# A change to a kernel

A Trainium2 kernel in raw Bass. Each change is traced through the code before it is run; then its result is given, and at the end why.

## The inputs

From the reference program:

~~~python
kernel_name = 'mk_xattn_ffn_d4_seqx_r8_7b8e86'
~~~

The reference program's inputs, by name, type and shape:

~~~text
x: float32 [16, 128, 128]
ctx_1024: float32 [16, 128, 128]
mask_Bx1xSxS2_bf0: bool [16, 1, 128, 128]
L0_xattn_Wq: float32 [128, 512]
L0_xattn_Wk: float32 [128, 512]
L0_xattn_Wv: float32 [128, 512]
L0_xattn_Wo: float32 [512, 128]
L0_xattn_bo: float32 [128]
L0_ffn_gate_w: float32 [8, 128]
L0_ffn_wg: float32 [8, 64, 128]
L0_ffn_wu: float32 [8, 64, 128]
L0_ffn_wd: float32 [8, 128, 64]
L0_ffn_sg: float32 [64, 128]
L0_ffn_su: float32 [64, 128]
L0_ffn_sd: float32 [128, 64]
L1_xattn_wq: float32 [128, 128]
L1_xattn_bq: float32 [128]
L1_xattn_wk: float32 [128, 128]
L1_xattn_bk: float32 [128]
L1_xattn_wv: float32 [128, 128]
L1_xattn_bv: float32 [128]
L1_ffn_gate_w: float32 [512, 128]
L1_ffn_up_w: float32 [512, 128]
L1_ffn_down_w: float32 [128, 512]
L1_ffn_s_in: float32 [1]
L1_ffn_s_in_down: float32 [1]
L2_xattn_w_q: float32 [128, 128]
L2_xattn_b_q: float32 [128]
L2_xattn_w_k: float32 [128, 128]
L2_xattn_b_k: float32 [128]
L2_xattn_w_v: float32 [128, 128]
L2_xattn_b_v: float32 [128]
L2_xattn_w_o: float32 [128, 128]
L2_xattn_b_o: float32 [128]
L2_ffn_weight: float32 [128, 128]
L2_ffn_bias: float32 [128]
L3_xattn_Wq: float32 [8, 128, 16]
L3_xattn_bq: float32 [8, 16]
L3_xattn_Wk: float32 [8, 128, 16]
L3_xattn_bk: float32 [8, 16]
L3_xattn_Wv: float32 [8, 128, 16]
L3_xattn_bv: float32 [8, 16]
L3_xattn_Wo: float32 [128, 128]
L3_ffn_w1: float32 [512, 128]
L3_ffn_b1: float32 [512]
L3_ffn_w2: float32 [128, 512]
L3_ffn_b2: float32 [128]
~~~

## The kernel

This version passes the check below. Parts that the changes do not touch are left out, as marked.

~~~python
from contextlib import ExitStack
import concourse.bass as bass
from concourse import mybir
F32 = mybir.dt.float32
BF16 = mybir.dt.bfloat16
U8 = mybir.dt.uint8
U32 = mybir.dt.uint32
ALU = mybir.AluOpType
ACT = mybir.ActivationFunctionType
AX = mybir.AxisListType
B = 16
T = 128
D = 128
P = 128
SLOTS = 4
EARLY = 2
LN_EPS = 1e-5
# ... lines 18 to 22 left out
F1 = 512
UNIT = 4
BLK = 16
FP4_MAX, FP8_MAX = 6.0, 448.0
MASKED = 2.0 ** 100
RNE23 = 1.5 * 2.0 ** 23
# ... lines 29 to 41 left out
def build_kernel(nc, a, out, scratch_q, scratch_k):
    ctx = ExitStack()
    with ctx:
        def sb(name, shape, dt=F32):
            return ctx.enter_context(nc.sbuf_tensor(name, shape, dt))
        def sem(name):
            return ctx.enter_context(nc.semaphore(name))
        bank = [ctx.enter_context(nc.psum_tensor(f"bank{i}", [P, 512], F32)) for i in range(8)]
        bank_bf = [b[:, :].bitcast(BF16) for b in bank]
# ... lines 51 to 53 left out
        def keep(name, src, shape, dt=F32, group=later):
# ... lines 55 to 63 left out
        bias_rows = keep("bias_rows", a["bias_rows"].partition_broadcast(P), [P, 7, D], group=loads_products)
# ... lines 65 to 74 left out
        b31 = keep("b31", a["L3_ffn_b1"].partition_broadcast(P), [P, F1])
        s_ins = keep("s_ins", a["s_ins"].partition_broadcast(P), [P, 2])
        mask_u8 = keep("mask_u8", a["mask"].rearrange("b q k -> q b k"), [P, B, T], U8)
        BO0, BV1, BV2, BV3, BO2, BF2, B32 = range(7)
        x_sb = sb("x_sb", [P, B, D])
# ... lines 80 to 82 left out
        ident_bf = sb("ident_bf", [P, P], BF16)
# ... lines 84 to 86 left out
        half_neg = sb("half_neg", [P, 1])
        neg_one = sb("neg_one", [P, 1])
        rms_eps = sb("rms_eps", [P, 1])
        inv_f1 = sb("inv_f1", [P, 1])
# ... lines 91 to 94 left out
        w31_q = sb("w31_q", [P, F1], BF16)
        w32_q = sb("w32_q", [P, 4, D], BF16)
        w_stats = sb("w_stats", [P, 8])
        w_all = sb("w_all", [P, 8])
        w_scale = sb("w_scale", [P, 16])
        ctx_slot = sb("ctx_slot", [P, SLOTS, T])
        stats = sb("stats", [P, SLOTS, 16])
        xn = sb("xn", [P, SLOTS, D])
# ... lines 103 to 123 left out
        yq = sb("yq", [P, SLOTS, D], BF16)
        yq_t = sb("yq_t", [P, SLOTS, T], BF16)
        hq = sb("hq", [P, SLOTS, F1], BF16)
        hq_t = att[:, :, 0:F1 // 2].bitcast(BF16)
        hid = sb("hid", [P, SLOTS, 576])
        gated = sb("gated", [P, SLOTS, 576])
        q0, k0 = hid, gated
        hs_t = sb("hs_t", [F0, SLOTS, T])
        tmp_a = sb("tmp_a", [P, 4 * P])
        tmp_b = sb("tmp_b", [P, 4 * P])
        probs_q = (tmp_a, tmp_b)
# ... lines 135 to 140 stand in the diff
        dst4 = probs[:, :, :].rearrange("p s w -> p (s w)").bitcast(BF16).rearrange("p (a s w) -> p a s w", a=2, s=4)
        y4a, y4b = tmp_a, tmp_b
        NY, NH = 4 * D // BLK, 4 * F1 // BLK
        small4 = small[:, :, :, :].rearrange("p s i n -> p (s i n)")
        y_scales = [small4[:, i * NY:(i + 1) * NY] for i in range(4)]
        h_scales = [[small4[:, (1 + 4 * a + i) * NH:(2 + 4 * a + i) * NH] for i in range(4)] for a in range(2)]
        GROUP = 4
        stats8 = small[:, :, :, :].rearrange("p s i n -> p (s i n)")[:, 0:B * 16].rearrange("p (b i) -> p b i", i=16)
        maxima8 = small[:, :, :, :].rearrange("p s i n -> p (s i n)")[:, B * 16:B * 16 + B // GROUP]
        yq8 = probs[:, :, :].rearrange("p s w -> p (s w)").bitcast(BF16)[:, 0:B * D]
# ... lines 151 to 157 stand in the diff
        WQ, NQ = 3 * F1, 3 * F1 // BLK
        w4_src, w31, w32, w4_a, w4_b = [in_w[:, a * F1:b * F1] for a, b in ((0, 3), (3, 4), (4, 5), (5, 6), (6, 7))]
        later += [(w4_src[:, 0:2 * F1].rearrange("p (c n) -> p c n", n=D),
# ... lines 161 to 164 left out
        def on(k, s):
            return 0 <= k - s < B
        def wait(eng, s, value):
            if isinstance(value, int) and value <= 0:
                return
            eng.wait_ge(s, value)
        def pipeline(eng, step, last, first=0, early=None, after=0):
            for t in range(first, SLOTS):
                step(t, t, 0)
            with eng.Fori(0, B // SLOTS - 1) as i:
                for j in range(SLOTS):
                    step(i * SLOTS + (SLOTS + j), SLOTS + j, i + 1)
            for t in range(B, B + last):
                step(t, t, t // SLOTS)
                if early and 0 <= t - B - after < EARLY:
                    early(t - B - after, t - B - after, 0)
        loaded, loaded_later = sem("loaded"), sem("loaded_later")
        loaded_ln, loaded_products = sem("loaded_ln"), sem("loaded_products")
        ln_var, ln_rstd = sem("ln_var"), sem("ln_rstd")
        x_done = sem("x_done")
        n_loads, n_later, n_ln, n_products = len(loads), len(later), len(loads_ln), len(loads_products)
        def sems(prefix, names):
            return Semaphores(sem, prefix, names.split())
        slot_loaded = [sem(f"slot_loaded{i}") for i in range(SLOTS)]
        q_saved = [sem(f"q_saved{i}") for i in range(SLOTS)]
        k_saved = [sem(f"k_saved{i}") for i in range(SLOTS)]
        prep = sems("prep", "ones bf stats all scales quant tr_ps tr")
        S = [sems(f"l{i}", "q_ps q_h q_r parts s mx sh shT_ps shT ex "
                           "st p v av ot oq_ps att attT_ps attT o_ps xb") for i in range(4)]
        ln = sems("ln", "xn xnT_ps xnT")
# ... lines 195 to 211 stand in the diff
        def slot_count(layer, c):
            if layer == 0:
                return 16 * (c + 1)
# ... lines 215 to 223 left out
        def _(sp):
# ... lines 225 to 249 left out
            for layer in range(1, 4):
# ... lines 251 to 256 left out
                def stack_up(stack, s, scratch):
                    rows = 6 * d
# ... lines 259 to 282 left out
            sp.wait_ge(x_done, B * 8)
            sp.dma_start(out.rearrange("b t d -> t b d"), x_sb[:, :, :]).then_inc(loaded, 16)
            sp.wait_ge(loaded, 16 * (n_loads + 1))
        @block.tensor
        def _(pe):
            mm, tr = nc.tensor.matmul, nc.tensor.transpose
# ... lines 289 to 296 stand in the diff
                        pe.wait_ge(prep["tr"], g)
                    for c in range(4):
                        last = tr(bank_bf[6][:, c * P:(c + 1) * P], wq_nat[:, g, c, :], ident_bf[:, :])
                    last.then_inc(prep["tr_ps"], 1)
                pe.wait_ge(prep["tr"], 3)
# ... lines 302 to 316 left out
            def scores(sm, layer, n, s, v):
# ... lines 318 to 323 left out
                for j in range(UNIT):
                    for r in range(2):
                        rows, g = slice(64 * r, 64 * r + 6 * D1), v * UNIT + j
# ... lines 327 to 330 left out
            def scores_t(sm, layer, n, s, v):
# ... lines 332 to 337 left out
                for j in range(UNIT):
                    g = v * UNIT + j
                    for r in range(2):
                        rows = slice(64 * r, 64 * r + 6 * D1)
                        mm(bank[2 + r][:, j * T:(j + 1) * T], k_stack[rows, s, g, :], q_stack[rows, s, g, :],
                           start=layer == 1, stop=False, skip_group_check=True)
                    for r in range(2):
                        rows = slice(64 * r, 64 * r + 64)
# ... lines 346 to 540 left out
                def turn_inputs(g):
                    pe.wait_ge(f["yq"], g + 1)
                    wait(pe, f["yT"], g)
                    for j in range(GROUP):
                        last = tr(bank_bf[0][:, j * P:(j + 1) * P], yq[:, j, :], ident_bf[:, :])
                    last.then_inc(f["yT_ps"], 1)
# ... lines 547 to 552 left out
                def turn_hidden(g, j):
                    n = g * GROUP + j
                    pe.wait_ge(f["hh"], n + 1)
                    wait(pe, f["hT"], n - 1)
                    dst = bank_bf[(6, 1)[j % 2]]
                    for c in range(4):
                        last = tr(dst[:, c * P:(c + 1) * P], dst4[:, g % 2, j, c * P:(c + 1) * P], ident_bf[:, :])
                    last.then_inc(f["hT_ps"], 1)
                def down(g):
                    wait(pe, x_done, 3 * B + g * GROUP)
                    for j in range(GROUP):
                        pe.wait_ge(f["hT"], g * GROUP + j + 1)
                        for c in range(4):
                            last = mm(bank[7][:, j * D:(j + 1) * D], hq_t[:, j, c * P:(c + 1) * P], wd1_q[:, c, :],
                                      start=c == 0, stop=c == 3)
                    last.then_inc(f["o_ps"], 1)
# ... lines 569 to 630 left out
            def ffn2(early):
                f = F[2]
                def products(g):
                    pe.wait_ge(f["yT"], g + 1)
                    wait(pe, x_done, 5 * B + (g - 1) * GROUP)
                    for j in range(GROUP):
                        last = mm(bank[6 + g % 2][:, j * D:(j + 1) * D], yt8[:, g, j * T:(j + 1) * T], w2_q[:, :],
                                  start=True, stop=True)
                    last.then_inc(f["o_ps"], 1)
                for g in range(B // GROUP):
                    pe.wait_ge(f["xn"], g + 1)
                    wait(pe, f["yT"], g - 1)
                    for j in range(GROUP):
                        last = tr(bank_bf[g % 2][:, j * P:(j + 1) * P], yq8[:, g, j * D:(j + 1) * D], ident_bf[:, :])
                    last.then_inc(f["yT_ps"], 1)
                    if g:
                        products(g - 1)
# ... lines 648 to 680 stand in the diff
            pipeline(pe, attention_step(1), 4, first=EARLY)
# ... lines 682 to 689 stand in the diff
            def turned_weights():
                for g in range(3):
                    act.wait_ge(prep["tr_ps"], g + 1)
                    dst = wd1_q[:, :, :].rearrange("p c n -> p (c n)") if g == 2 else wgu1_q[:, g, :]
                    activation(dst, bank_bf[6][:, 0:F1], ACT.Copy).then_inc(prep["tr"], 1)
            def attention_step(layer):
                sm = S[layer]
                U = (H0 if layer in (0, 3) else H1) // UNIT
                d = {0: D0, 1: D1, 2: D1, 3: D3}[layer]
                def step(t, k, c):
# ... lines 700 to 814 left out
            def ffn1(early):
# ... lines 816 to 822 left out
                def hidden_turned(g, j):
                    act.wait_ge(f["hT_ps"], g * GROUP + j + 1)
                    wait(act, f["o_ps"], g)
                    activation(hq_t[:, j, :], bank_bf[(6, 1)[j % 2]][:, 0:F1], ACT.Copy).then_inc(f["hT"], 1)
# ... lines 827 to 830 left out
                def clip(g, h):
# ... lines 832 to 838 left out
                    for j in (2 * h, 2 * h + 1):
                        activation(dst4[:, g % 2, j, :], a4[:, j * F1:(j + 1) * F1], ACT.Identity,
                                   bias=act_c[:, 2:3]).then_inc(f["cl"], 1)
                def inputs_turned(g):
                    act.wait_ge(f["yT_ps"], g + 1)
                    activation(yq_t[:, :, :].rearrange("p s w -> p (s w)"), bank_bf[0][:, 0:GROUP * P], ACT.Copy
                               ).then_inc(f["yT"], 1)
# ... lines 846 to 868 left out
            def ffn0_step():
                f = F[0]
                def step(t, k, c):
                    s0, s1, s3 = k % SLOTS, (k - 1) % SLOTS, (k - 3) % SLOTS
                    if on(k, 3):
                        act.wait_ge(f["hT_ps"], t - 2)
                        activation(att_t[:, s3, :], bank[6][:, :], ACT.Copy).then_inc(f["hT"], 1)
                    if on(k, 1):
                        act.wait_ge(f["g_ps"], t)
                        activation(gated[:, s1, 0:F1], bank[2 + 2 * (s1 % 2)][:, :], ACT.Silu)
                        act.wait_ge(f["e"], 2 * t - 1)
                        activation(gated[:, s1, F1:F1 + F0], from_x[:, s1, 8:8 + F0], ACT.Silu).then_inc(f["sg"], 1)
                    if on(k, 0):
                        act.wait_ge(f["yT_ps"], t + 1)
                        wait(act, f["u_ps"], t - 3)
                        activation(xn_t[:, s0, :], bank[0][:, 0:P], ACT.Copy).then_inc(f["yT"], 1)
                return step
            def ffn2(early):
                f = F[2]
                for g in range(B // GROUP):
                    act.wait_ge(f["yT_ps"], g + 1)
# ... lines 890 to 912 stand in the diff
            pipeline(act, attention_step(1), 4, first=EARLY, early=ffn1_head, after=1)
# ... lines 914 to 921 stand in the diff
            nc.gpsimd.memset(ones[:, :], 1.0)
            nc.gpsimd.memset(shift[:, :, :], 0.0)
            nc.gpsimd.memset(half_neg[:, :], -0.5)
# ... lines 925 to 931 stand in the diff
            nc.gpsimd.memset(v1[:, :, :, D1:D1 + 1], 1.0)
            nc.gpsimd.memset(v2[:, :, :, D1:D1 + 1], 1.0).then_inc(prep["ones"], 1)
            pool.drain()
            def weight_stats():
                pool.wait_ge(prep["stats"], 1)
                nc.gpsimd.partition_all_reduce(w_all[:, 0:4], w_stats[:, 0:4], P, bass.bass_isa.ReduceOp.max)
                nc.gpsimd.partition_all_reduce(w_all[:, 4:6], w_stats[:, 4:6], P, bass.bass_isa.ReduceOp.add
                                               ).then_inc(prep["all"], 1)
            def rstd(half, t, k):
                s = k % SLOTS
                pool.wait_ge(ln_var, B * half + t + 1)
                tt(stats[:, s, 9:10], stats[:, s, 8:9], half_neg[:, :], ALU.pow).then_inc(ln_rstd, 1)
            def attention_step(layer):
                sm = S[layer]
                U = (H0 if layer in (0, 3) else H1) // UNIT
                def step(t, k, c):
                    s = k % SLOTS
                    def deviation(t, k):
# ... lines 950 to 957 left out
                        tt(stats[:, s, 10:11], stats[:, s, 10:11], stats[:, s, 9:10], ALU.mult).then_inc(ln_rstd, 1)
                    def residual():
                        sD = (k - 4) % SLOTS
                        pool.wait_ge(sm["att"], t - 3)
                        tt(x_sb[:, t - 4, :], att_t[:, sD, 0:D], x_sb[:, t - 4, :], ALU.add).then_inc(x_done, 1)
# ... lines 963 to 967 left out
                        return
                    if layer == 3 and k == 0:
# ... lines 970 to 976 stand in the diff
                            cp = nc.gpsimd.tensor_copy(
                                v3_slot[:, s, :, :, 0:D3].rearrange("p u j e -> p (u j) e"),
# ... lines 979 to 983 left out
                        cp.then_inc(sm["v"], 1)
                        if k % SLOTS != SLOTS - 1:
# ... lines 986 to 992 stand in the diff
                           ).then_inc(sm["parts"], 1)
                        if layer == 2:
                            pool.wait_ge(ln["xn"], layer * B + t + 1)
# ... lines 996 to 1002 stand in the diff
                           ).then_inc(L0x["kk_parts"], 1)
                    if layer == 0 and k == 2:
                        weight_stats()
                return step
            def rstd4(g):
                st = stats4_[:, g % 2, :, :]
                pool.wait_ge(ln_var, 3 * B + (g + 1) * GROUP)
# ... lines 1010 to 1012 left out
                tt(st[:, :, 10], st[:, :, 10], st[:, :, 9], ALU.mult).then_inc(ln_rstd, GROUP)
# ... lines 1014 to 1016 left out
            def ffn1(early):
                f = F[1]
                def scaled(g, j):
                    rs = h_scales[g % 2][3][:, j * F1 // BLK:(j + 1) * F1 // BLK]
                    tt(blocks(a4[:, j * F1:(j + 1) * F1], F1 // BLK), blocks(hid_src[:, j * F1:(j + 1) * F1], F1 // BLK),
                       per_block(rs, F1 // BLK), ALU.mult).then_inc(f["p1"], 1)
                def quantized(g, j):
                    sc = h_scales[g % 2][1][:, j * F1 // BLK:(j + 1) * F1 // BLK]
# ... lines 1025 to 1040 left out
            def ffn0_step():
                f = F[0]
                def step(t, k, c):
                    s1, s2 = (k - 1) % SLOTS, (k - 2) % SLOTS
                    if on(k, 0):
                        rstd(1, t, k)
                    if on(k, 1):
                        pool.wait_ge(f["e"], 2 * t)
                        tt(small[:, s1, 2, 0:E0], euler[:, :], small[:, s1, 1, 0:E0], ALU.pow).then_inc(f["pw"], 1)
                    if on(k, 2):
                        pool.wait_ge(f["h"], 2 * (t - 1))
                        experts = hid[:, s2, 0:F1].rearrange("p (e f) -> p e f", e=E0)
                        tt(experts, experts,
                           small[:, s2, 8, 0:E0].rearrange("p (e o) -> p e o", o=1).to_broadcast([P, E0, F0]),
                           ALU.mult).then_inc(f["hh"], 1)
                return step
            def ffn2(early):
                for g in range(B // GROUP):
# ... lines 1059 to 1094 stand in the diff
            pipeline(pool, attention_step(1), 4, first=EARLY, early=ffn1_head, after=1)
            rstd4(1)
# ... lines 1097 to 1104 stand in the diff
            reduce, copy = nc.vector.tensor_reduce, nc.vector.tensor_copy
            drain = nc.vector.drain
            def block_scales(src, n, tiles, gs, up):
                am, sc, ex, rs = tiles
                reduce(am, blocks(src, n), AX.X, ALU.max, apply_absolute_value=True)
# ... lines 1110 to 1150 left out
                dve.sem_inc(prep["bf"], 1)
# ... lines 1152 to 1160 left out
                dve.sem_inc(prep["stats"], 1)
# ... lines 1162 to 1202 left out
            def weights_8_and_ternary():
# ... lines 1204 to 1206 left out
                for src, dst, col in ((w31, w31_q[:, :], 14),
# ... lines 1208 to 1210 left out
                    ts(work_a, work_a, RNE23, 1.0, ALU.subtract, ALU.min)
                    drain()
                    last = ts(dst, work_a, -1.0, None, ALU.max)
                    drain()
                last.then_inc(prep["scales"], 1)
# ... lines 1216 to 1222 stand in the diff
                    wait(dve, ln["xn"], half // 2 * B + t - 3)
                nc.vector.bn_stats(stats[:, s, 0:6], x_sb[:, t, :])
                drain()
                nc.vector.bn_aggr(stats[:, s, 6:8], stats[:, s, 0:6])
                drain()
                ts(stats[:, s, 8:9], stats[:, s, 7:8], LN_EPS, None, ALU.add).then_inc(ln_var, 1)
            def normalize(half, t, k, dst):
                s = k % SLOTS
                dve.wait_ge(ln_rstd, B * half + t + 1)
                return ts(dst, x_sb[:, t, :], stats[:, s, 6:7], stats[:, s, 9:10], ALU.subtract, ALU.mult)
            def residual(t4, psum, s, scale=None, half=0):
                x = x_sb[:, t4, :]
                if scale is None:
                    tt(x, psum, x, ALU.add).then_inc(x_done, 1)
                else:
                    stt(x, psum, scale, x, ALU.mult, ALU.add).then_inc(x_done, 1)
            def attention_step(layer):
                sm = S[layer]
                H = H0 if layer in (0, 3) else H1
                U = H // UNIT
                def step(t, k, c):
# ... lines 1244 to 1407 left out
            def ffn1(early):
                f = F[1]
                def hidden(g):
                    wait(dve, f["p1"], g * GROUP)
                    for j in range(GROUP):
                        n = g * GROUP + j
                        dve.wait_ge(f["sg"], n + 1)
                        dve.wait_ge(f["u_ps"], n + 1)
                        stt(hid_src[:, j * F1:(j + 1) * F1], bank[3 + 2 * (j % 2)][:, :], w_scale[:, 6:7],
                            gated[:, j, 0:F1], ALU.mult, ALU.mult).then_inc(f["h"], 1)
                    drain()
                    wait(dve, f["hh"], (g - 1) * GROUP)
                    block_scales(hid_src, NH, h_scales[g % 2], w_scale[:, 1:2], gs_up[:, 1:2]).then_inc(f["sc"], 1)
# ... lines 1421 to 1426 left out
                def outputs(g):
                    x = x_sb[:, g * GROUP:(g + 1) * GROUP, :].rearrange("p b d -> p (b d)")
                    dve.wait_ge(f["o_ps"], g + 1)
                    stt(x, bank[7][:, :], w_scale[:, 7:8], x, ALU.mult, ALU.add).then_inc(x_done, GROUP)
# ... lines 1431 to 1446 left out
            def ffn0_step():
                f = F[0]
                def step(t, k, c):
                    s0, s1, s2, s3, s4 = [(k - i) % SLOTS for i in range(5)]
                    G1, G2 = on(k, 1), on(k, 2)
                    logits = from_x[:, s1, 0:E0]
                    low1, less1 = small[:, s1, 0, 0:1], small[:, s1, 1, 0:E0]
                    e2, probs2, best, first, both, weight = [small[:, s2, i, 0:E0] for i in (2, 3, 4, 6, 7, 8)]
                    total, index = small[:, s2, 0, 1:3], small[:, s2, 5, 0:E0]
# ... lines 1456 to 1462 stand in the diff
                        normalize(1, t, k, xn[:, s0, :]).then_inc(f["xn"], 1)
                    if G1:
                        dve.wait_ge(f["s_ps"], t)
                    if k == 1:
                        dve.wait_ge(L0x["kk_parts"], B)
                    if G1:
                        copy(from_x[:, s1, :], bank[1][:, 0:136]).then_inc(f["e"], 1)
                    if G2:
                        dve.wait_ge(f["pw"], t - 1)
# ... lines 1472 to 1504 left out
            def seqs(g):
# ... lines 1506 to 1527 left out
            def ffn2(early):
                f = F[2]
                groups = B // GROUP
                def quantized(g):
                    quantize8(flat(y2[:, seqs(g), :]), yq8[:, g, :], w_scale[:, 12:13]).then_inc(f["xn"], 1)
                def residuals(g):
                    x = x_sb[:, seqs(g), :]
                    dve.wait_ge(f["o_ps"], g + 1)
                    stt(flat(x), bank[6 + g % 2][:, :], w_scale[:, 11:12], flat(x), ALU.mult, ALU.add)
                    drain()
                    tt(x, x, bias_rows[:, BF2:BF2 + 1, :].to_broadcast([P, GROUP, D]), ALU.add).then_inc(x_done, GROUP)
                for g in range(EARLY, groups):
# ... lines 1540 to 1547 stand in the diff
                ts(w_scale[:, 11:12], w_all[:, 7:8], w_scale[:, 9:10], 1.0 / FP8_MAX, ALU.mult, ALU.mult)
                drain()
                ts(w_scale[:, 12:13], w_scale[:, 12:13], FP8_MAX, None, ALU.mult)
                drain()
                quantized(0)
                for g in range(groups):
                    drain()
                    if g + 1 < groups:
                        quantized(g + 1)
# ... lines 1557 to 1623 stand in the diff
    from concourse import mybir as mb
    from concourse.bass_utils import run_bass_kernel_spmd as run
# ... lines 1626 to 1677 left out
~~~

## The check

Each version is built for the chip and then run in the instruction-level simulator with its race detector on. The run must end, and the outputs must be finite and agree with the reference within bounds. A version can fail by a data race, a semaphore race, a deadlock, NaN or inf, wrong values, a read of memory that it has not written, or a refusal by the build. The simulator fills memory that was never written with NaN and refuses most reads of bytes that still belong to an earlier tile. The race detector takes semaphore waits and drains, with what follows from them, as order. Queue order serves between TensorE's matmuls and transposes, except in the row-tile case below; on another engine it does not order a compute instruction's write after an earlier compute instruction's read, whatever the distance. It also counts as data races, when nothing orders them, two engines on one PSUM bank and 32-partition quadrant, reads included; two matmuls from different row tiles of one tiling mode into one bank and quadrant; and two Pool instructions in which different Q7 cores both read or both write the same 16 partitions, the cores being counted from each operand's start partition. A wait on an engine's compute instruction covers its earlier compute instructions. Most reads of SBUF or PSUM bytes last written under another tensor's name are refused, padding included.

## Change 1, to the kernel above

~~~diff
--- before.py
+++ after.py
@@ -135,6 +135,9 @@
         small = sb("small", [P, SLOTS, 12, 32])
         top = sb("top", [P, SLOTS, 8], U32)
         from_x = resid[:, :, :, :].rearrange("p s l k -> p s (l k)")[:, :, 0:E0 + 2 * F0]
+        work3 = sb("work3", [P, 4, F1])
+        cols3 = sb("cols3", [P, 2, 8, 8])
+        w_inv3 = sb("w_inv3", [P, 8])
         hid_src = v0[:, :, :, :].rearrange("p s h d -> p (s h d)")[:, 0:4 * F1]
         a4 = att_t[:, :, :].rearrange("p s w -> p (s w)")
         b4 = hid[:, :, :].rearrange("p s w -> p (s w)")[:, 0:2 * F1].bitcast(BF16)
@@ -151,7 +154,7 @@
         yq8 = yq8.rearrange("p (g w) -> p g w", w=GROUP * D)
         yt8 = hq_t
         gs_up = sb("gs_up", [P, 2])
-        act_c = sb("act_c", [P, 4])
+        act_c = sb("act_c", [P, 5])
         stats4_ = sb("stats4", [P, 2, 4, 16])
         y2 = v1[:, :, :, :].rearrange("p b h d -> p (b h d)")[:, 0:B * D].rearrange("p (b d) -> p b d", d=D)
         in_w = stacks_sb[:, :, :, :, :].rearrange("p a s h k -> p (a s h k)").bitcast(F32)
@@ -195,17 +198,16 @@
         L0x = sems("l0x", "k_ps k v_ps v vv_ps vv kk_ps kk_h kk_r kk_parts")
         F = [sems(f"f{i}", "xn yT_ps yT g_ps u_ps s_ps sg h hh hT_ps hT hs o_ps "
                            "e pw fx yq sc p1 b r cl") for i in range(4)]
-        gate = {e: sem(f"gate_{e}") for e in ("dve", "act", "pool", "pe")}
-        S2L = sems("f2x", "amax all")
+        gate = sem("gate")
         def blocks(ap, n):
             return ap.rearrange("p (n b) -> p n b", b=BLK)
         def per_block(ap, n):
             return ap.rearrange("p (n o) -> p n o", o=1).to_broadcast([P, n, BLK])
-        def held(eng, name, s, value):
+        def held(eng, s, value):
             if isinstance(value, int) and value <= 0:
                 return
             eng.wait_ge(s, value)
-            eng.sem_inc(gate[name], 1)
+            eng.sem_inc(gate, 1)
         Q_SAVES = len(TERMS)
         K_SAVES = 3 * len(TERMS)
         PER_SEQ = (0, 16 * 4, 16 * 4, 16 * 2)
@@ -289,8 +291,7 @@
             pe.wait_ge(loaded_ln, 16 * n_ln)
             pe.wait_ge(prep["ones"], 1)
             def turn_weights():
-                pe.wait_ge(prep["bf"], 1)
-                pe.wait_ge(prep["quant"], 1)
+                pe.wait_ge(prep["bf"], 2)
                 pe.wait_ge(L0x["kk_r"], 3 * B)
                 for g in range(3):
                     if g >= 1:
@@ -648,33 +649,50 @@
                     if 0 <= g - 2 < EARLY:
                         early(g - 2, g - 2, 0)
                 products(B // GROUP - 1)
-            def ffn3_step():
+            def ffn3():
                 f = F[3]
-                def step(t, k, c):
-                    s1, s3 = (k - 1) % SLOTS, (k - 3) % SLOTS
-                    if k == 1:
-                        pe.wait_ge(S[3]["p"], 2 * B)
-                    if on(k, 1):
-                        pe.wait_ge(f["xn"], t)
-                        tr(bank_bf[0][:, 0:P], yq[:, s1, :], ident_bf[:, :]).then_inc(f["yT_ps"], 1)
-                    if on(k, 3):
-                        pe.wait_ge(f["hh"], t - 2)
-                        for j in range(4):
-                            last = tr(bank_bf[6][:, j * P:(j + 1) * P], hq[:, s3, j * P:(j + 1) * P], ident_bf[:, :])
-                        last.then_inc(f["hT_ps"], 1)
-                    if on(k, 1):
-                        pe.wait_ge(f["yT"], t)
-                        wait(pe, f["h"], t - 2)
-                        mm(bank[2 + s1 % 2][:, :], yq_t[:, s1, :], w31_q[:, :], start=True, stop=True
+                def turn_inputs(r):
+                    pe.wait_ge(f["yq"], r + 1)
+                    wait(pe, f["yT"], r)
+                    for j in range(GROUP):
+                        last = tr(bank_bf[0][:, j * P:(j + 1) * P], yq[:, j, :], ident_bf[:, :])
+                    last.then_inc(f["yT_ps"], 1)
+                def products(r):
+                    pe.wait_ge(f["yT"], r + 1)
+                    for j in range(GROUP):
+                        wait(pe, f["h"], (r - 1) * GROUP + j + 1)
+                        mm(bank[(1, 7, 2, 3)[j]][:, :], yq_t[:, j, :], w31_q[:, :], start=True, stop=True
                            ).then_inc(f["g_ps"], 1)
-                    if on(k, 3):
-                        pe.wait_ge(f["hT"], t - 2)
-                        wait(pe, x_done, 7 * B + t - 3)
-                        for j in range(4):
-                            last = mm(bank[7][:, 128:256], hq_t[:, s3, j * P:(j + 1) * P], w32_q[:, j, :],
-                                      start=j == 0, stop=j == 3)
-                        last.then_inc(f["o_ps"], 1)
-                return step
+                def turn_hidden(g, j):
+                    n = g * GROUP + j
+                    pe.wait_ge(f["hh"], 2 * g + j // 2 + 1)
+                    wait(pe, f["hT"], n - 1)
+                    for c in range(4):
+                        last = tr(bank_bf[(4, 6)[j % 2]][:, c * P:(c + 1) * P], hq[:, j, c * P:(c + 1) * P],
+                                  ident_bf[:, :])
+                    last.then_inc(f["hT_ps"], 1)
+                def down(g, j):
+                    pe.wait_ge(f["hT"], g * GROUP + j + 1)
+                    if j == 0:
+                        wait(pe, x_done, 7 * B + g * GROUP)
+                    for c in range(4):
+                        last = mm(bank[5][:, j * D:(j + 1) * D], hq_t[:, j, c * P:(c + 1) * P], w32_q[:, c, :],
+                                  start=c == 0, stop=c == 3)
+                    last.then_inc(f["o_ps"], 1)
+                turn_inputs(0)
+                pe.wait_ge(S[3]["p"], 2 * B)
+                pe.wait_ge(S[3]["ot"], B)
+                products(0)
+                for r in range(1, B // GROUP + 2):
+                    if r >= 2:
+                        for j in range(GROUP):
+                            turn_hidden(r - 2, j)
+                            if j:
+                                down(r - 2, j - 1)
+                        down(r - 2, GROUP - 1)
+                    if r < B // GROUP:
+                        turn_inputs(r)
+                        products(r)
             pipeline(pe, attention_step(0), 4, early=ffn0_step(), after=2)
             turn_weights()
             pipeline(pe, ffn0_step(), 4, first=EARLY, early=attention_step(1))
@@ -682,8 +700,8 @@
             ffn1(attention_step(2))
             pipeline(pe, attention_step(2), 4, first=EARLY)
             ffn2(attention_step(3))
-            pipeline(pe, attention_step(3), 4, first=EARLY, early=ffn3_step(), after=2)
-            pipeline(pe, ffn3_step(), 4, first=EARLY)
+            pipeline(pe, attention_step(3), 4, first=EARLY)
+            ffn3()
         @block.scalar
         def _(act):
             activation = nc.scalar.activation
@@ -890,23 +908,60 @@
                     activation(yt8[:, g, :], bank_bf[g % 2][:, 0:GROUP * T], ACT.Copy).then_inc(f["yT"], 1)
                     if 0 <= g - 2 < EARLY:
                         early(g - 2, g - 2, 0)
-            def ffn3_step():
+            def inputs3(r):
+                st = stats4_[:, r % 2, :, :]
+                act.wait_ge(ln_rstd, 7 * B + (r + 1) * GROUP)
+                wait(act, F[3]["yq"], r)
+                for j in range(GROUP):
+                    activation(xn[:, j, :], x_sb[:, r * GROUP + j, :], ACT.Identity, scale=st[:, j, 9:10],
+                               bias=st[:, j, 10:11]).then_inc(F[3]["xn"], 1)
+            def ffn3_head(e, k, c):
+                if e == EARLY - 1:
+                    inputs3(0)
+            def ffn3():
                 f = F[3]
-                def step(t, k, c):
-                    s1, s2, s3 = (k - 1) % SLOTS, (k - 2) % SLOTS, (k - 3) % SLOTS
-                    if on(k, 1):
-                        act.wait_ge(f["yT_ps"], t)
-                        activation(yq_t[:, s1, :], bank_bf[0][:, 0:P], ACT.Copy).then_inc(f["yT"], 1)
-                    if on(k, 3):
-                        act.wait_ge(f["hT_ps"], t - 2)
-                        activation(hq_t[:, s3, :], bank_bf[6][:, 0:F1], ACT.Copy).then_inc(f["hT"], 1)
-                    if on(k, 2):
-                        act.wait_ge(f["h"], t - 1)
-                        activation(hid[:, s2, 0:F1], gated[:, s2, 0:F1], ACT.Gelu)
+                def inputs_turned(r):
+                    act.wait_ge(f["yT_ps"], r + 1)
+                    wait(act, f["g_ps"], r * GROUP)
+                    activation(yq_t[:, :, :].rearrange("p s w -> p (s w)"), bank_bf[0][:, 0:GROUP * P], ACT.Copy
+                               ).then_inc(f["yT"], 1)
+                def gelu(g, j):
+                    n = g * GROUP + j
+                    act.wait_ge(f["h"], n + 1)
+                    activation(hid[:, j, 0:F1], gated[:, j, 0:F1], ACT.Gelu).then_inc(f["e"], 1)
+                def squares(g, j):
+                    activation(gated[:, j, 0:F1], hid[:, j, 0:F1], ACT.Square,
+                               accum_out=cols3[:, (g + 1) % 2, 6, j:j + 1]).then_inc(f["sg"], 1)
+                def scaled(g, j):
+                    if j == 0:
+                        act.wait_ge(f["sc"], g + 2)
+                        wait(act, f["hh"], 2 * g)
+                    activation(work3[:, j, :], hid[:, j, 0:F1], ACT.Identity, scale=cols3[:, (g + 1) % 2, 4, j:j + 1],
+                               bias=act_c[:, 4:5]).then_inc(f["p1"], 1)
+                def hidden_turned(g, j):
+                    act.wait_ge(f["hT_ps"], g * GROUP + j + 1)
+                    wait(act, f["o_ps"], (g - 1) * GROUP + j + 1)
+                    activation(hq_t[:, j, :], bank_bf[(4, 6)[j % 2]][:, 0:F1], ACT.Copy).then_inc(f["hT"], 1)
+                inputs_turned(0)
+                inputs3(1)
+                for r in range(1, B // GROUP + 2):
+                    for j in range(GROUP):
+                        if r >= 2:
+                            hidden_turned(r - 2, j)
+                        if r <= B // GROUP:
+                            gelu(r - 1, j)
+                    if r <= B // GROUP:
                         act.drain()
-                        activation(gated[:, s2, 0:F1], hid[:, s2, 0:F1], ACT.Square,
-                                   accum_out=stats[:, s2, 12:13]).then_inc(f["sg"], 1)
-                return step
+                        for j in range(GROUP):
+                            squares(r - 1, j)
+                        scaled(r - 1, 0)
+                        scaled(r - 1, 1)
+                        if r < B // GROUP:
+                            inputs_turned(r)
+                        scaled(r - 1, 2)
+                        scaled(r - 1, 3)
+                    if r + 1 < B // GROUP:
+                        inputs3(r + 1)
             pipeline(act, attention_step(0), 4, early=ffn0_step(), after=2)
             turned_weights()
             pipeline(act, ffn0_step(), 4, first=EARLY, early=attention_step(1))
@@ -914,8 +969,8 @@
             ffn1(attention_step(2))
             pipeline(act, attention_step(2), 4, first=EARLY)
             ffn2(attention_step(3))
-            pipeline(act, attention_step(3), 4, first=EARLY, early=ffn3_step(), after=2)
-            pipeline(act, ffn3_step(), 4, first=EARLY)
+            pipeline(act, attention_step(3), 4, first=EARLY, early=ffn3_head, after=1)
+            ffn3()
         @block.gpsimd
         def _(pool):
             tt = nc.gpsimd.tensor_tensor
@@ -925,7 +980,7 @@
             nc.gpsimd.memset(neg_one[:, :], -1.0)
             nc.gpsimd.memset(rms_eps[:, :], LN_EPS)
             nc.gpsimd.memset(inv_f1[:, :], 1.0 / F1)
-            for i, value in enumerate((FP4_MAX, 2 * FP4_MAX, -FP4_MAX, -1.0)):
+            for i, value in enumerate((FP4_MAX, 2 * FP4_MAX, -FP4_MAX, -1.0, RNE23)):
                 nc.gpsimd.memset(act_c[:, i:i + 1], value)
             nc.gpsimd.memset(euler[:, :], 2.718281828459045)
             nc.gpsimd.memset(v0[:, :, :, D0:D0 + 1], 1.0)
@@ -970,7 +1025,7 @@
                         nc.gpsimd.memset(v3_slot[:, :, :, :, D3:32], 0.0)
                         pool.drain()
                     if layer:
-                        held(pool, "pool", sm["av"], (t - 3) * U)
+                        held(pool, sm["av"], (t - 3) * U)
                         if layer == 2:
                             nc.gpsimd.tensor_copy(mask_bf[:, s, :], mask_u8[:, t, :])
                         if layer == 3:
@@ -986,7 +1041,7 @@
                             deviation(t + 1, k + 1)
                         if layer == 1 and on(k, 4):
                             residual()
-                        held(pool, "pool", sm["q_r"], t + 1)
+                        held(pool, sm["q_r"], t + 1)
                         nc.gpsimd.tensor_copy(q_parts[:, s, 1, :], resid[:, s, 0, :])
                         pool.drain()
                         tt(q_parts[:, s, 2, :], resid[:, s, 0, :], q_parts[:, s, 1, :], ALU.subtract
@@ -996,7 +1051,7 @@
                             tt(x_sb[:, t, :], x_sb[:, t, :], bias_rows[:, BO2, :], ALU.add).then_inc(sm["xb"], 1)
                     elif on(k, 1):
                         s = (k - 1) % SLOTS
-                        held(pool, "pool", L0x["kk_r"], 3 * t)
+                        held(pool, L0x["kk_r"], 3 * t)
                         nc.gpsimd.tensor_copy(k_parts[:, s, :, 1, :], resid[:, s, :, :])
                         pool.drain()
                         tt(k_parts[:, s, :, 2, :], resid[:, s, :, :], k_parts[:, s, :, 1, :], ALU.subtract
@@ -1059,36 +1114,51 @@
                     pool.wait_ge(ln_var, 5 * B + (g + 1) * GROUP)
                     tt(stats8[:, g * GROUP:(g + 1) * GROUP, 9], stats8[:, g * GROUP:(g + 1) * GROUP, 8],
                        half_neg[:, 0:1].to_broadcast([P, GROUP]), ALU.pow).then_inc(ln_rstd, GROUP)
-                pool.wait_ge(S2L["amax"], 1)
+                pool.wait_ge(prep["stats"], 2)
                 nc.gpsimd.partition_all_reduce(w_scale[:, 12:13], w_scale[:, 11:12], P,
-                                               bass.bass_isa.ReduceOp.max).then_inc(S2L["all"], 1)
+                                               bass.bass_isa.ReduceOp.max).then_inc(prep["all"], 1)
                 for t in range(EARLY):
                     early(t, t, 0)
-            def ffn3_step():
+            def deviations3(r):
+                st = stats4_[:, r % 2, :, :]
+                pool.wait_ge(ln_var, 7 * B + (r + 1) * GROUP)
+                tt(st[:, :, 10], st[:, :, 6], act_c[:, 3:4].to_broadcast([P, GROUP]), ALU.mult)
+                tt(st[:, :, 9], st[:, :, 8], half_neg[:, 0:1].to_broadcast([P, GROUP]), ALU.pow)
+                pool.drain()
+                tt(st[:, :, 10], st[:, :, 10], st[:, :, 9], ALU.mult).then_inc(ln_rstd, GROUP)
+                tt(st[:, :, 11], st[:, :, 7], st[:, :, 9], ALU.mult)
+                pool.drain()
+                tt(st[:, :, 11], st[:, :, 11], st[:, :, 9], ALU.mult)
+                pool.drain()
+                tt(st[:, :, 11], st[:, :, 11], rms_eps[:, :].to_broadcast([P, GROUP]), ALU.add)
+                pool.drain()
+                tt(cols3[:, r % 2, 1, 4:8], st[:, :, 11], half_neg[:, 0:1].to_broadcast([P, GROUP]), ALU.pow
+                   ).then_inc(F[3]["fx"], 1)
+            def ffn3_head(e, k, c):
+                if e == 0:
+                    deviations3(0)
+            def ffn3():
                 f = F[3]
-                def step(t, k, c):
-                    s0, s2 = k % SLOTS, (k - 2) % SLOTS
-                    def col(s, i):
-                        return stats[:, s, i:i + 1]
-                    if on(k, 0):
-                        rstd(7, t, k)
-                        pool.drain()
-                        tt(col(s0, 10), col(s0, 7), col(s0, 9), ALU.mult)
-                        tt(y2[:, t, :], x_sb[:, t, :], bias_rows[:, B32, :], ALU.add)
-                        pool.drain()
-                        tt(col(s0, 10), col(s0, 10), col(s0, 9), ALU.mult)
-                        pool.drain()
-                        tt(col(s0, 10), col(s0, 10), rms_eps[:, :], ALU.add)
-                        pool.drain()
-                        tt(col(s0, 11), col(s0, 10), half_neg[:, :], ALU.pow).then_inc(f["fx"], 1)
-                    if on(k, 2):
-                        pool.wait_ge(f["sg"], t - 1)
-                        tt(col(s2, 13), col(s2, 12), inv_f1[:, :], ALU.mult)
-                        pool.drain()
-                        tt(col(s2, 13), col(s2, 13), rms_eps[:, :], ALU.add)
-                        pool.drain()
-                        tt(col(s2, 14), col(s2, 13), half_neg[:, :], ALU.pow).then_inc(f["pw"], 1)
-                return step
+                def outputs_base(g):
+                    seqs = slice(g * GROUP, (g + 1) * GROUP)
+                    pool.wait_ge(ln_var, 7 * B + (g + 1) * GROUP)
+                    tt(y2[:, seqs, :], x_sb[:, seqs, :], bias_rows[:, B32:B32 + 1, :].to_broadcast([P, GROUP, D]),
+                       ALU.add)
+                def deviations_hidden(g):
+                    ss = cols3[:, (g + 1) % 2, 6, 0:4]
+                    pool.wait_ge(f["sg"], (g + 1) * GROUP)
+                    tt(ss, ss, inv_f1[:, :].to_broadcast([P, GROUP]), ALU.mult)
+                    pool.drain()
+                    tt(ss, ss, rms_eps[:, :].to_broadcast([P, GROUP]), ALU.add)
+                    pool.drain()
+                    tt(cols3[:, (g + 1) % 2, 1, 0:4], ss, half_neg[:, 0:1].to_broadcast([P, GROUP]), ALU.pow
+                       ).then_inc(f["pw"], 1)
+                deviations3(1)
+                for r in range(1, B // GROUP + 1):
+                    outputs_base(r - 1)
+                    deviations_hidden(r - 1)
+                    if r + 1 < B // GROUP:
+                        deviations3(r + 1)
             pipeline(pool, attention_step(0), 1)
             pool.wait_ge(L0x["vv"], 3 * B)
             pipeline(pool, ffn0_step(), 4, early=attention_step(1))
@@ -1097,8 +1167,8 @@
             ffn1(attention_step(2))
             pipeline(pool, attention_step(2), 0, first=EARLY)
             ffn2(attention_step(3))
-            pipeline(pool, attention_step(3), 0, first=EARLY)
-            pipeline(pool, ffn3_step(), 4)
+            pipeline(pool, attention_step(3), 2, first=EARLY, early=ffn3_head, after=1)
+            ffn3()
         @block.vector
         def _(dve):
             ts, tt, stt = nc.vector.tensor_scalar, nc.vector.tensor_tensor, nc.vector.scalar_tensor_tensor
@@ -1216,7 +1286,7 @@
             def ln_stats(half, t, k):
                 s = k % SLOTS
                 if half:
-                    held(dve, "dve", x_done, B * half + t + 1 - B)
+                    held(dve, x_done, B * half + t + 1 - B)
                 elif k == SLOTS:
                     dve.wait_ge(loaded, 16 * n_loads)
                 if half in (2, 4):
@@ -1456,7 +1526,7 @@
                     if on(k, 0):
                         ln_stats(1, t, k)
                     if on(k, 4):
-                        held(dve, "dve", f["o_ps"], t - 3)
+                        held(dve, f["o_ps"], t - 3)
                         residual(t - 4, bank[7][:, 128:256], s4)
                     if on(k, 0):
                         wait(dve, f["yT_ps"], t - 3)
@@ -1540,8 +1610,8 @@
                     ffn2_head(g, g, 0)
                 group_normalized(groups - 1)
                 drain()
-                reduce(w_scale[:, 11:12], maxima8, AX.X, ALU.max).then_inc(S2L["amax"], 1)
-                dve.wait_ge(S2L["all"], 1)
+                reduce(w_scale[:, 11:12], maxima8, AX.X, ALU.max).then_inc(prep["stats"], 1)
+                dve.wait_ge(prep["all"], 2)
                 ts(w_all[:, 7:8], w_scale[:, 12:13], 1e-12, None, ALU.max)
                 drain()
                 nc.vector.reciprocal(w_scale[:, 12:13], w_all[:, 7:8])
@@ -1557,67 +1627,106 @@
                     residuals(g)
                     if 0 <= g - 1 < EARLY:
                         early(g - 1, g - 1, 0)
-            def ffn3_step():
+            def stats3(r):
+                st = stats4_[:, r % 2, :, :]
+                dve.wait_ge(x_done, 6 * B + (r + 1) * GROUP)
+                wait(dve, F[3]["xn"], (r - 1) * GROUP)
+                wait(dve, F[3]["fx"], r - 1)
+                for j in range(GROUP):
+                    nc.vector.bn_stats(st[:, j, 0:6], x_sb[:, r * GROUP + j, :])
+                drain()
+                for j in range(GROUP):
+                    nc.vector.bn_aggr(st[:, j, 6:8], st[:, j, 0:6])
+                drain()
+                ts(st[:, :, 8], st[:, :, 7], LN_EPS, None, ALU.add).then_inc(ln_var, GROUP)
+            def scales3(r):
+                first, end = (0 if r else 4), (8 if r < B // GROUP else 4)
+                top, rms, scale, inverse, factor, unit = [cols3[:, r % 2, i, first:end] for i in range(6)]
+                if r < B // GROUP:
+                    dve.wait_ge(F[3]["xn"], (r + 1) * GROUP)
+                    reduce(cols3[:, r % 2, 0, 4:8], xn[:, :, :], AX.X, ALU.max, apply_absolute_value=True)
+                    dve.wait_ge(F[3]["fx"], r + 1)
+                if r:
+                    dve.wait_ge(F[3]["pw"], r)
+                drain()
+                tt(scale, top, rms, ALU.mult)
+                drain()
+                ts(scale, scale, 1e-5, None, ALU.max)
+                drain()
+                nc.vector.reciprocal(inverse, scale)
+                tt(unit, scale, w_inv3[:, first:end], ALU.mult)
+                drain()
+                last = stt(factor, inverse, 127.0, rms, ALU.mult, ALU.mult)
+                last.then_inc(F[3]["sc"], 1)
+            def round_inputs3(r):
+                drain()
+                for j in range(GROUP):
+                    ts(tmp_a[:, j * D:(j + 1) * D], xn[:, j, :], cols3[:, r % 2, 4, 4 + j:5 + j], RNE23,
+                       ALU.mult, ALU.add)
+                drain()
+                wait(dve, F[3]["yT_ps"], r)
+                ts(yq[:, :, :].rearrange("p s w -> p (s w)"), tmp_a[:, :], RNE23, 127.0, ALU.subtract, ALU.min
+                   ).then_inc(F[3]["yq"], 1)
+            def ffn3_head(e, k, c):
+                if e == 0:
+                    for i, col in ((0, 13), (4, 10)):
+                        ts(w_inv3[:, i:i + 4], w_scale[:, col:col + 1].to_broadcast([P, 4]), 1.0 / 127.0, None,
+                           ALU.mult)
+                    stats3(0)
+                else:
+                    scales3(0)
+                    round_inputs3(0)
+            def ffn3():
                 f = F[3]
-                def step(t, k, c):
-                    s0, s1, s2, s3, s4 = [(k - i) % SLOTS for i in range(5)]
-                    rows = []
-                    if on(k, 1):
-                        rows.append((xn[:, s1, :], stats[:, s1, 11:12], w_scale[:, 10:11], small[:, s1, 1, 0:8],
-                                     tmp_b[:, 0:D], yq[:, s1, :], "xn"))
-                    if on(k, 3):
-                        rows.append((hid[:, s3, 0:F1], stats[:, s3, 14:15], w_scale[:, 13:14], small[:, s3, 2, 0:8],
-                                     tmp_a[:, 0:F1], hq[:, s3, :], "hh"))
-                    if on(k, 0):
-                        ln_stats(7, t, k)
-                    if on(k, 4):
-                        held(dve, "dve", f["o_ps"], t - 3)
-                        stt(x_sb[:, t - 4, :], bank[7][:, 128:256], small[:, s4, 2, 0:1], y2[:, t - 4, :],
-                            ALU.mult, ALU.add).then_inc(x_done, 1)
-                    if on(k, 3):
-                        dve.wait_ge(f["sg"], t - 2)
-                        reduce(small[:, s3, 2, 2:3], hid[:, s3, 0:F1], AX.X, ALU.max, apply_absolute_value=True)
-                    drain()
-                    if on(k, 1):
-                        dve.wait_ge(f["fx"], t)
-                    if on(k, 3):
-                        dve.wait_ge(f["pw"], t - 2)
-                    for src, rms, w_inv, cols, work, dst, name in rows:
-                        ts(cols[:, 3:4], cols[:, 2:3], rms, 1e-5, ALU.mult, ALU.max)
-                    drain()
-                    for src, rms, w_inv, cols, work, dst, name in rows:
-                        nc.vector.reciprocal(cols[:, 4:5], cols[:, 3:4])
-                        ts(cols[:, 0:1], cols[:, 3:4], w_inv, 1.0 / 127.0, ALU.mult, ALU.mult)
-                    drain()
-                    for src, rms, w_inv, cols, work, dst, name in rows:
-                        ts(cols[:, 1:2], cols[:, 4:5], rms, 127.0, ALU.mult, ALU.mult)
-                    drain()
-                    for src, rms, w_inv, cols, work, dst, name in rows:
-                        ts(work, src, cols[:, 1:2], RNE23, ALU.mult, ALU.add)
-                    drain()
-                    for src, rms, w_inv, cols, work, dst, name in rows:
-                        ts(dst, work, RNE23, 127.0, ALU.subtract, ALU.min).then_inc(f[name], 1)
-                    if on(k, 2):
-                        dve.wait_ge(f["g_ps"], t - 1)
-                        stt(gated[:, s2, 0:F1], bank[2 + s2 % 2][:, :], small[:, s2, 1, 0:1], b31[:, :],
-                            ALU.mult, ALU.add).then_inc(f["h"], 1)
-                    if on(k, 0):
-                        normalize(7, t, k, xn[:, s0, :])
-                        drain()
-                        reduce(small[:, s0, 1, 2:3], xn[:, s0, :], AX.X, ALU.max, apply_absolute_value=True)
-                return step
+                def hidden(g, j):
+                    n = g * GROUP + j
+                    dve.wait_ge(f["g_ps"], n + 1)
+                    if g:
+                        dve.wait_ge(f["sg"], n - GROUP + 1)
+                    stt(gated[:, j, 0:F1], bank[(1, 7, 2, 3)[j]][:, :], cols3[:, g % 2, 5, 4 + j:5 + j], b31[:, :],
+                        ALU.mult, ALU.add).then_inc(f["h"], 1)
+                def maxima(g):
+                    dve.wait_ge(f["e"], (g + 1) * GROUP)
+                    reduce(cols3[:, (g + 1) % 2, 0, 0:4], hid[:, :, 0:F1], AX.X, ALU.max, apply_absolute_value=True)
+                def round_hidden(g, h):
+                    dve.wait_ge(f["p1"], g * GROUP + 2 * h + 2)
+                    wait(dve, f["hT_ps"], (g - 1) * GROUP + 2 * h + 2)
+                    ts(hq[:, 2 * h:2 * h + 2, :], work3[:, 2 * h:2 * h + 2, :], RNE23, 127.0, ALU.subtract, ALU.min
+                       ).then_inc(f["hh"], 1)
+                def outputs(g):
+                    dve.wait_ge(f["o_ps"], (g + 1) * GROUP)
+                    for j in range(GROUP):
+                        t = g * GROUP + j
+                        stt(x_sb[:, t, :], bank[5][:, j * D:(j + 1) * D], cols3[:, (g + 1) % 2, 5, j:j + 1],
+                            y2[:, t, :], ALU.mult, ALU.add).then_inc(x_done, 1)
+                stats3(1)
+                for r in range(1, B // GROUP + 2):
+                    if r <= B // GROUP:
+                        for j in range(GROUP):
+                            hidden(r - 1, j)
+                        if r + 1 < B // GROUP:
+                            stats3(r + 1)
+                        maxima(r - 1)
+                        scales3(r)
+                    if r < B // GROUP:
+                        round_inputs3(r)
+                    if r >= 2:
+                        outputs(r - 2)
+                    if r <= B // GROUP:
+                        round_hidden(r - 1, 0)
+                        round_hidden(r - 1, 1)
             dve.wait_ge(prep["ones"], 1)
             dve.wait_ge(loaded_ln, 16 * n_ln)
             pipeline(dve, attention_step(0), 4, early=ffn0_step(), after=2)
             drain()
-            dve.sem_inc(prep["quant"], 1)
+            dve.sem_inc(prep["bf"], 1)
             pipeline(dve, ffn0_step(), 4, first=EARLY, early=attention_step(1))
             pipeline(dve, attention_step(1), 4, first=EARLY, early=ffn1_head, after=1)
             ffn1(attention_step(2))
             pipeline(dve, attention_step(2), 4, first=EARLY, early=ffn2_head, after=1)
             ffn2(attention_step(3))
-            pipeline(dve, attention_step(3), 4, first=EARLY, early=ffn3_step(), after=2)
-            pipeline(dve, ffn3_step(), 4, first=EARLY)
+            pipeline(dve, attention_step(3), 4, first=EARLY, early=ffn3_head, after=1)
+            ffn3()
 def kernel(**inputs):
     import numpy as np
     import concourse.bacc as bacc
~~~

### Trace

1. The diff, in order.
 - New SBUF: `work3` (8192 B per partition), `cols3` (512 B), `w_inv3` (32 B). `act_c` grows to 5 columns, the fifth holding RNE23.
 - Semaphores: four `gate` become one, `held` loses its name argument, and `S2L` is removed.
 - `prep["quant"]` becomes a second `prep["bf"]`. `S2L` amax/all become a second `prep["stats"]`/`prep["all"]`.
 - PE: `ffn3_step` becomes a group-wise `ffn3` with banks 0, (1,7,2,3), (4,6) and 5, and no early part.
 - ACT: `inputs3`, the gelu/squares/scaled chain and `hidden_turned`.
 - Pool: `deviations3`, `outputs_base`, `deviations_hidden`. The layer-3 pipeline tail goes from 0 to 2, with a head.
 - DVE: `stats3`, `scales3`, `round_inputs3`, `hidden`, `maxima`, `round_hidden`, `outputs`, with a head at `after=1`.

2. Shared semaphores. Do Pool and DVE increments of `gate` meet a wait? No printed line waits on `gate`, so nothing can be satisfied ambiguously. `prep["bf"]` gets both increments from DVE, and PE waits for 2, so it needs both. `prep["stats"]` has DVE as its printed producer: Pool waits 1, then 2. `prep["all"]` is produced by Pool: DVE waits 2 only after sending the second stats increment. Closed.

3. Pool tail. `attention_step(3)` now runs k=16 and 17 on Pool. Would `held(pool, sm["q_r"], t + 1)` wait for 17? A `return` stands before that code, its condition left out. Layer 1 already runs k=16..19, so some such return exists; whether it covers layer 3 is not printed. At t=17, `t-B-after` is 0 and `deviations3(0)` runs.

4. Heads. DVE t=17: `stats3(0)` waits `x_done` 6B+4=100, then brings `ln_var` to 7B+4=116. Pool waits 116 and raises `ln_rstd` to 116 and `fx` to 1. ACT t=18: `inputs3(0)` waits 116, writes xn, `xn`=4. DVE t=18: `scales3(0)` waits xn 4 and fx 1, `sc`=1; `round_inputs3(0)` gives yq=1. No cycle.

5. Rounds for deadlock, r=1.
 - DVE `hidden(0,j)` needs `g_ps` j+1. PE `products(0)` needs yT 1. ACT `inputs_turned(0)` needs yT_ps 1.
 - DVE `stats3(2)` needs xn 4 and fx 1. `maxima(0)` needs e 4. `scales3(1)` needs xn 8, fx 2, pw 1.
 - Pool runs `deviations3(1)` first, then `outputs_base(0)`, then `deviations_hidden(0)` at sg 4. ACT ran `inputs3(1)` before the loop and reaches `squares` without sc. All are met.
 - `scaled(0,0)` needs sc 2. ACT sends p1=2 before `inputs_turned(1)`, which needs yq=2 through PE. DVE sends yq in `round_inputs3(1)` before it waits on p1. No circle.

6. r=2 and the last rounds.
 - PE `turn_hidden(0,2)` needs hh 2 and hT 1, and `down(0,0)` needs x_done 112. ACT's `hidden_turned(0,j)` is interleaved with `gelu(1,j)`, which needs h 5+j; DVE `hidden(1,j)` needs g_ps 5+j and sg j+1, present from round 1.
 - DVE `scales3(2)` needs xn 12, which `inputs3(2)` sent at the end of ACT's round 1. `outputs(0)` needs o_ps 4, from `hidden_turned(0,3)`.
 - r=3: `down(1,0)` needs x_done 116, given by `outputs(0)`.
 - r=4: `scales3(4)` takes columns 0:4 only and needs pw 4; Pool's last trip gives it.
 - r=5: `outputs(3)` brings x_done to 128, the final `B * 8`. Closed.

7. `cols3` by parity. `scales3(g)` writes unit 4:8 at g%2, read by `hidden(g)`. `scales3(g+1)` writes factor and unit 0:4 at (g+1)%2, read by `scaled(g)` and `outputs(g)`. Is an old value overwritten early? `scales3(3)` overwrites parity 1, last read by `outputs(0)` in DVE round 2, by `hidden(1)` in round 2 and by ACT `scaled(0)`, which `round_hidden(0,1)` awaited at p1 4. Drains lie between on DVE. Pool's `deviations3(r)` write to rms 4:8 follows ln_var from `stats3(r)`, issued after `scales3(r-2)` and its drains. Pool's rms 0:4 follows sg, which ACT sends after h, which DVE sends after `scales3(g-1)`. Column 6: ACT rewrites it only after sc, which implies pw of the earlier group. Closed.

8. Same-engine write after read on ACT: `gelu(1,j)` overwrites `hid` that `scaled(0,j)` read, and queue order does not count. DVE `round_hidden(0,1)` waits p1 4 before `hidden(1,j)` increments h, and ACT waits h, so the order exists. `squares` overwrites `gated` after `act.drain()`. `hidden(g,j)` waits sg (g-1)*4+j+1. `work3` is reused after hh 2g. Closed.

9. Other buffers.
 - `xn`: `inputs3(r)` waits yq r, after both DVE reads.
 - `stats4_`: `stats3(r)` waits xn (r-1)*4 and fx r-1, covering ACT and Pool readers of that parity.
 - `yq` waits yT_ps r, `yq_t` waits g_ps 4r.
 - `hq` waits hT_ps (g-1)*4+2h+2, `hq_t` waits o_ps (g-1)*4+j+1.
 - `tmp_a` is reused behind a drain.
 - `outputs_base(g)` reads x_sb that `outputs(g)` overwrites: DVE waited pw g+1, sent later by Pool, so it is covered. y2 is written before the same pw.

10. PSUM in steady state. Bank 0: PE waits yT r. Banks (1,7,2,3): PE waits h (r-1)*4+j+1. Banks 4/6: PE waits hT n-1, the transpose two back. Bank 5: PE waits x_done for all four of the previous group and DVE waits all four o_ps. The four column groups in bank 5 run one after another, so each `start` clears only bits of finished groups, by the Trainium skill's PSUM page.

11. PSUM at the attention tail. `turn_inputs(0)` waits only yq 1, sent after DVE step 18, and `products(0)` adds `S[3]["p"]` 32 and `S[3]["ot"]` 16. Its h waits are all ≤0. Could DVE's step-19 residual still read bank 7 or 1? Nothing printed orders `products(0)` after x_done 112. The bank of layer 3's output product is left out. Bank 5 does wait x_done 112, in `down`. No fault can be shown from the printed lines, but this is the weakest place. The same holds for `tmp_a`, which is also `probs_q`, written at DVE t=18: its attention uses are left out.

12. Values.
 - `w_inv3` takes column 13 for hidden and 10 for inputs, times 1/127, as the removed rows did.
 - The rms follows the same formula: var·rstd², plus eps, to the power -0.5.
 - ACT Identity computes scale·x+RNE23 with one rounding, by the Trainium skill's ScalarE page. The former DVE multiply then add may differ by an odd quantisation tie only.
 - Input normalisation is x·rstd − mean·rstd, equal up to rounding.

13. Legality. Pool touches only SBUF. Each new SBUF name is written before it is read: `cols3` tops by reduces, `w_inv3` in the head, `act_c` column 4 by the memset loop over five values. SBUF grows about 8.5 KiB and the total cannot be formed.

14. Weighing: waits, parities and final counts all close, and no certain fault is found. The riskiest new access is the first use of banks 1 and 7 in `products(0)`; if it failed, the result would be a bank race. The forecast is a pass.

Verdict before the run: it passes the check (chance of passing: 72 in 100).

### Result

The version passed the check. It also gave the right result on a Trainium2 chip.

## Why change 1 passed

A near version failed with a data race:

~~~text
PsumBankConflict: PSUM bank conflict (core 0): DVE READ(bank5) and the earlier PE WRITE(bank5) both use PSUM bank 5, partitions 0-31, and nothing orders them: the earlier instruction is PE instruction #4220 and engine DVE is only synchronized with PE instructions through #4212.
Prior Instruction I-4228 :  PE Matmult out=[dt.float32@bank5_set+384:[[512, 128], [1, 128]]] in=[dt.bfloat16@w32_q_set+384:[[512, 128], [1, 128]], dt.bfloat16@att_set+3456:[[4096, 128], [1, 128]]] start_tensor_calc=False stop_tensor_calc=True tile_size=(128, 128) tile_position=(0, 0)  update:S[f3_o_ps]++1
[cut]
~~~

From that version to this one:

~~~diff
--- before.py
+++ after.py
@@ -1695,7 +1695,7 @@
                        ).then_inc(f["hh"], 1)
                 def outputs(g):
+                    dve.wait_ge(f["o_ps"], (g + 1) * GROUP)
                     for j in range(GROUP):
                         t = g * GROUP + j
-                        dve.wait_ge(f["o_ps"], t + 1)
                         stt(x_sb[:, t, :], bank[5][:, j * D:(j + 1) * D], cols3[:, (g + 1) % 2, 5, j:j + 1],
                             y2[:, t, :], ALU.mult, ALU.add).then_inc(x_done, 1)
~~~

The place where the near version broke is bank 5. The four `down(g, j)` calls of a group write different columns of one bank: `bank[5][:, j * D:(j + 1) * D]`, all 128 partitions, hence the same quadrants. DVE `outputs(g)` reads those columns. Here it first runs `dve.wait_ge(f["o_ps"], (g + 1) * GROUP)`, so every PE write of the group is complete before the first read. In the other direction PE runs `wait(pe, x_done, 7 * B + g * GROUP)` at `j == 0`, so the next group starts only after all four reads of the last one.

The near version waited `dve.wait_ge(f["o_ps"], t + 1)` inside the loop. The read of column group j could then overlap the write of group j+1. The message names such a write: `bank5_set+384` is the j=3 column group, its semaphore is `f3_o_ps`, and DVE is synchronized only through PE #4212 while the write is #4220. Disjoint columns do not help. The rule, stated by the message and by the Trainium skill's PSUM page, is that two engines must be ordered per bank and 32-partition quadrant, reads included.

The trace in hindsight. The forecast was right. Step 10 decided it: it pairs the `x_done` wait with "DVE waits all four o_ps", the line whose absence failed the near version. It mentions the bank's `start` flags but does not say that a wait per column group would collide. Steps 3 and 11 rested on left-out lines: the condition of Pool's `return`, layer 3's output bank, and the attention uses of `tmp_a`. The pass settles for the simulator that none of them breaks the check. Step 14 named banks 1 and 7 in `products(0)` as riskiest; the near failure was in bank 5, already closed in step 10.

To carry over. When several matmul outputs are packed into columns of one PSUM bank and quadrant and another engine reads them piece by piece, check that its first read waits for the last write of the group (unless each later write waits for the read before it), and that the next group's first write waits for the last read.
